# A change to a kernel

A Trainium2 kernel in Tile. Each change is traced through the code before it is run; then its result is given, and at the end why.

## The inputs

The reference program's inputs, by name, type and shape:

~~~text
x: float32 [8, 2048, 256]
adj: int32 [2048, 2048]
L0_gnn_Wq: float32 [256, 256]
L0_gnn_bq: float32 [256]
L0_gnn_Wk: float32 [256, 256]
L0_gnn_bk: float32 [256]
L0_gnn_Wv: float32 [256, 256]
L0_gnn_bv: float32 [256]
L0_gnn_Wo: float32 [256, 256]
L0_gnn_bo: float32 [256]
L0_gnn_gamma: float32 [256]
L0_gnn_beta: float32 [256]
L1_gnn_W: float32 [256, 256]
L1_gnn_a: float32 [128]
~~~

## The kernel

This version passes the check below. Parts that the changes do not touch are left out, as marked.

~~~python
from contextlib import ExitStack
import concourse.bass as bass
import concourse.tile as tile
from concourse import mybir
from concourse.masks import make_identity
from concourse._compat import with_exitstack
F32 = mybir.dt.float32
BF16 = mybir.dt.bfloat16
I32 = mybir.dt.int32
FP8 = mybir.dt.float8e5
AF = mybir.ActivationFunctionType
ALU = mybir.AluOpType
PSUM = bass.MemoryType.PSUM
P = 128
EPS = 1e-5
GONE = -float(2**53)
NEG_MAX = -3.0e38
EDGE = 80.0
FULL = 57344.0
def bcast(ap, axis, n):
    ap = ap.unsqueeze(axis)
    shape = list(ap.shape)
    shape[axis] = n
    return ap.broadcast_to(shape)
def mean_rstd(nc, small, mv, n, tag):
    rstd = small.tile([P, n], F32, tag=tag, name=tag)
    nc.vector.tensor_scalar(rstd, mv[:, :, 1], EPS, None, ALU.add)
    nc.scalar.activation(rstd, rstd, AF.Sqrt)
    nc.vector.reciprocal(rstd, rstd)
    return rstd
def row_stats(nc, small, mv, row):
    st = small.tile([P, 6], F32, tag="st", name="st")
    nc.vector.bn_stats(st, row)
    nc.vector.bn_aggr(mv, st)
# ... lines 35 to 37 left out
):
    nc = tc.nc
    B, N, F = x.shape
    H = 4
    DH = F // H
    QB = 512
    HALF = 2 * QB
    NQB = N // QB
    NKT = N // P
    NCH = N // 256
    NT = QB // P
    FC = F // P
    const = ctx.enter_context(tc.tile_pool(name="const_l", bufs=1))
    big = ctx.enter_context(tc.tile_pool(name="big", bufs=2))
    small = ctx.enter_context(tc.tile_pool(name="small", bufs=2))
    ctx.enter_context(tc.manual_schedule())
    first_layer = ctx.enter_context(ExitStack())
    weights_of = first_layer.enter_context(tc.tile_pool(name="first_e", bufs=10))
    psum = first_layer.enter_context(tc.tile_pool(name="first_psum", bufs=1, space=PSUM))
    rest = []
    def pair(dtype=F32):
        n = QB if dtype == F32 else 2 * QB
        return psum.tile([P, 2, n], dtype, tag="big", name="big", bufs=3)
    def banks(name):
        return [psum.tile([P, QB], F32, tag=f"both{k}", name=name) for k in range(2)]
    def aux(dtype=F32):
        return rest[0] if rest else pair(dtype)[:, 0, :]
    def heads_tile(name, tag, bufs=2):
        return big.tile([P, 2, QB], F32, tag=tag, name=name, bufs=bufs)
    loads = []
    def load(rows, blk):
        xb = big.tile([P, NT, F], F32, tag="x", name="x", bufs=3)
        loads.append((xb, rows[blk * QB : (blk + 1) * QB, :].rearrange("(t p) f -> p t f", p=P)))
        if here[0] < 0 or here[0] >= len(steps) - 1:
            fetch_all()
        return xb
    def fetch_all():
        while loads:
            nc.sync.dma_start(*loads.pop(0))
    def ahead(rows):
        coming = load(rows, 0)
        for blk in range(NQB):
            xb = coming
            if blk + 1 < NQB:
                coming = load(rows, blk + 1)
            yield xb
    power = const.tile([P, 1], F32, tag="power", name="power")
    nc.vector.memset(power, -0.5)
    def norms():
        rstd = small.tile([P, NKT], F32, tag="rstd", name="rstd", bufs=3)
        off = small.tile([P, NKT], F32, tag="off", name="off", bufs=3)
        return rstd, off
    def roots(mv, rstd, off, of):
        nc.gpsimd.tensor_scalar(rstd[:, of], mv[:, of, 1], EPS, None, ALU.add)
        nc.gpsimd.tensor_tensor(rstd[:, of], rstd[:, of], power.broadcast_to([P, of.stop - of.start]), ALU.pow)
        nc.gpsimd.tensor_scalar(off[:, of], mv[:, of, 0], -1.0, None, ALU.mult)
        nc.gpsimd.tensor_tensor(off[:, of], off[:, of], rstd[:, of], ALU.mult)
    def normal(xb, blk, two, norm):
        rstd, off = norm
        hs = []
        for t in (2 * two, 2 * two + 1):
            n = blk * NT + t
            h = big.tile([P, F], F32, tag="h", name="h", bufs=3)
            nc.scalar.activation(
                h, xb[:, t, :], AF.Relu, scale=rstd[:, n : n + 1], bias=off[:, n : n + 1]
            )
            hs.append(h)
        return hs
    def narrow(to, lhsT, rhs, start, stop, columns=range(0, P, 32)):
        for j, n in enumerate(columns):
            nc.tensor.matmul(
                to[32 * j : 32 * j + 32], lhsT[:, n : n + 32], rhs, start=start, stop=stop
            )
    def mixed(t):
        return [256 * c + 64 * t + r for c in range(2) for r in (0, 32)]
    def flip(to, tile):
        nc.tensor.transpose(to, tile, ident)
    def turn(hs, two, hT):
        ps = aux().rearrange("p (t c r) -> p c t r", t=2, c=FC)
        for u in range(2):
            for c in range(FC):
                flip(ps[:, c, u, :], hs[u][:, c * P : (c + 1) * P])
        nc.scalar.copy(
            hT[:, :, two * 256 : (two + 1) * 256].rearrange("p c (t r) -> p c t r", t=2), ps
        )
# ... lines 123 to 140 left out
    def later(k=1):
        n = here[0]
        while here[0] < n + k:
            yield False
    def tick():
        moved = False
        for steps_of in list(quiet):
            got = next(steps_of, quiet)
            if got is quiet:
                quiet.remove(steps_of)
            moved = moved or got is not False
        return moved
    def advance(all_of=True):
        moved = all_of and tick()
        for steps_of in list(aside):
            got = next(steps_of, aside)
            if got is aside:
                aside.remove(steps_of)
            moved = moved or got is not False
            if got is None:
                break
        return moved
    def drain(until=lambda: False):
        while not until() and advance():
            pass
    limit = const.tile([P, NQB, NKT, QB], FP8, tag="limit", name="limit")
    below = const.tile([P, NQB, 2 * NT], F32, tag="below", name="below")
    made = []
    ones = const.tile([P, 32], F32, tag="ones", name="ones")
    nc.vector.memset(ones, 1.0)
    adj_in = [big.tile([P, 1024], I32, tag="kv", name="adj_in", bufs=12) for _ in range(3)]
    masks = [big.tile([P, 1024], BF16, tag=tag, name="masks", bufs=1) for tag in "rs"]
    turned_masks = big.tile([P, 2, 8, P], BF16, tag="c1", name="turned", bufs=1)
    def in_tiles(keys, t):
        return keys.rearrange("p (c t r) -> p t c r", c=2, t=NT)[:, t]
    def limits():
        parts = [(qb, t, half) for qb in range(NQB) for half in range(2) for t in range(NT)]
        def fetch(k):
            qb, t, half = parts[k]
            q0 = qb * QB + t * P
            raw = adj_in[k % 3]
            nc.sync.dma_start(raw, adj[q0 : q0 + P, half * 1024 : (half + 1) * 1024])
            return raw
        def turn_over(k):
            m = masks[k % 2 if k < NT else 0]
            nc.scalar.copy(
                m.rearrange("p (b t c r) -> p b c t r", b=2, t=NT, c=2),
                raws[k].rearrange("p (b c t r) -> p b c t r", b=2, c=2, t=NT),
            )
            nc.sync.dma_start(turned_masks[:, k % 2], m, transpose=True)
        def find_negative(k):
            qb, t, half = parts[k]
            found = below[:, qb, 2 * t + half : 2 * t + half + 1]
            if k < 2 * NT:
                least_of = small.tile([P, 1], I32, tag="bad", name="lowest", bufs=1)
                nc.vector.tensor_reduce(least_of, raws[k], mybir.AxisListType.X, ALU.min)
                nc.vector.tensor_scalar(found, least_of, 0.0, -1.0, ALU.min, ALU.mult)
            else:
                nc.scalar.activation(raws[k], raws[k], AF.Relu, scale=-1.0, accum_out=found)
        def compare(k):
            qb, t, half = parts[k]
            nc.vector.tensor_scalar(
                limit[:, qb, half * 8 : (half + 1) * 8, t * P : (t + 1) * P],
                turned_masks[:, k % 2], 0.0, 0.5, ALU.not_equal, ALU.subtract, saturate=False,
            )
            if t == NT - 1:
                made.append((qb, half))
        raws = [fetch(k) for k in range(3)]
        def turns():
            for k in range(len(parts)):
                turn_over(k)
                find_negative(k)
                if k + 3 < len(parts):
                    raws.append(fetch(k + 3))
                yield
        def compares():
            for k in range(len(parts)):
                compare(k)
                yield
        return turns(), compares()
    qkv, norm_of = {}, {}
    TURN = (3, NCH + 3, 2 * NCH + 3, 3 * NCH + 3)
    ITEMS = {
# ... lines 224 to 227 left out
    def first_of(b):
        return (b - 1) * NQB * NCH
    def slot_of(b, n):
        return n if b != 1 else 9 + (n - 3) * 23 // 29
    def due(b, n, early=0):
        while b and here[0] < first_of(b) + slot_of(b, n) - early:
            yield False
    def turning(b, blk, ready, turned, hTs):
        while len(ready) <= blk:
            yield False
        for two in range(NT // 2):
            yield from due(b, TURN[blk] + two, 1)
            hs = normal(ready[blk], blk, two, norm_of[b])
            yield b == 0 or two == 0
            yield from due(b, TURN[blk] + two)
            if two == 0:
                tag, bufs = {(0, 1): ("kv", 12), (0, 3): ("o", 2)}.get((b, blk), ("hT", 1))
                hTs[blk] = big.tile([P, FC, QB], F32, tag=tag, name="hT", bufs=bufs)
# ... lines 246 to 249 left out
    def item(b, name, blk, hT, qs, ks, vs):
        if name == "v":
            yield from due(b, ITEMS[name][blk])
            r = big.tile([P, NT, F], F32, tag="kv", name="v", bufs=12)
# ... lines 254 to 261 left out
        if name == "q":
            r = big.tile([P, FC, QB], F32, tag="q", name="qT", bufs=4)
        else:
            r = big.tile([P, FC, QB], F32, tag="kv", name="kT", bufs=12)
# ... lines 266 to 284 left out
        def part(name, blk):
            return turning(0, blk, ready, turned, hTs) if name == "t" else item(0, name, blk, hTs[blk], *qkv[0])
# ... lines 287 to 306 left out
    def batch(b):
        qkv[b] = ([], [], [])
        rstd, off = norm_of[b] = norms()
        mv = small.tile([P, NKT, 2], F32, tag="mv", name="mv", bufs=1)
        ready, turned = [], []
        def slot():
            n = here[0]
            while b and here[0] < n + 1:
                yield False
        def statistics():
            for blk in range(NQB):
                while (
                    here[0] < first_of(b) + slot_of(b, TURN[blk]) - (5 if b > 1 else 7) or len(turned) < blk
                    if b
                    else blk > len(turned) + 2
                ):
                    yield False
# ... lines 324 to 346 left out
    PART = {"q": 0.5 / EDGE, "k": 1.0}
    wT, raw_of = {}, {}
    def fetch_weights(name, w, tag):
        raw_of[name] = big.tile([P, FC, F], F32, tag=tag, name="w_raw", bufs=2)
        nc.sync.dma_start(raw_of[name], w.rearrange("(c p) f -> p c f", p=P))
    def turn_weights(name):
        wT[name] = const.tile([P, FC, F], F32, tag=f"w{name}", name=f"w{name}")
        for ic in range(FC):
            ps = aux()[:, :F]
            for oc in range(FC):
                nc.tensor.transpose(
                    ps[:, oc * P : (oc + 1) * P], raw_of[name][:, oc, ic * P : (ic + 1) * P], ident
                )
            nc.scalar.copy(wT[name][:, ic, :], ps)
# ... lines 361 to 363 left out
    for name, v in (("q", bq), ("k", bk)):
        bcol[name] = const.tile([P, FC], F32, tag=f"b{name}", name=f"b{name}")
# ... lines 366 to 371 left out
    for name, v in (("o", bo), ("gamma", gamma), ("beta", beta)):
        brow[name] = const.tile([P, F], F32, tag=f"r{name}", name=f"r{name}")
        nc.sync.dma_start(brow[name], v.partition_broadcast(P))
    bv_col = small.tile([P, 2], F32, tag="bv", name="bv", bufs=1)
# ... lines 376 to 386 left out
    def bias():
        spread_bv = big.tile([P, 2, P], F32, tag="h", name="spread_bv", bufs=3)
        nc.vector.tensor_copy(spread_bv, bcast(bv_col, 2, P))
        yield from later()
        ps = aux()[:, :F]
        for s in range(2):
            nc.tensor.matmul(
                ps, spread_bv[:, s, :], wT["o"][:, s, :], start=(s == 0), stop=(s == 1)
            )
        nc.vector.scalar_tensor_tensor(brow["o"], ps, float(NCH), brow["o"], ALU.mult, ALU.add)
        yield
    both_of = const.tile([P, 32], F32, tag="both_of", name="both_of")
# ... lines 399 to 401 left out
    def scores(qb, blk, t, hp, qs, ks):
# ... lines 403 to 414 left out
        e = weights_of.tile([P, 2, QB], F32, tag="E", name="E")
# ... lines 416 to 419 left out
    def exponential(e):
        nc.scalar.activation(e, e, AF.Exp, scale=0.25 * EDGE)
    def weigh(hp, t, e, v, both):
        for hh in range(2):
            mine = slice((2 * hp + hh) * DH, (2 * hp + hh + 1) * DH)
            for c in range(2):
                own = slice(64 * c, 64 * c + 64)
                nc.tensor.matmul(
                    both[c][64 * hh : 64 * hh + 64, :],
                    v[own, t, mine],
                    e[own, hh, :],
                    start=(t == 0),
                    stop=(t == NT - 1),
                )
    def add_up(added, sums):
        for hh in range(2):
            for half in range(2):
                n = 2 * hh + half
                nc.tensor.matmul(
                    sums[32 * n : 32 * n + 32, :],
                    both_of,
                    added[:, hh, half * 256 : (half + 1) * 256],
                    start=True,
                    stop=True,
                )
    def divide(sums):
        s = big.tile([P, 256], F32, tag="s", name="s", bufs=1)
        nc.scalar.copy(s, sums)
        got = small.tile([P, 16], F32, tag="sum", name="sum")
        nc.sync.dma_start(got, s[0:P:16, :].rearrange("n (j i) -> n j i", i=16))
        return got
    def invert(got):
        nc.vector.reciprocal(got, got)
        held = dram.tile([8, 256], F32, tag="inv", name="inv", bufs=3)
        nc.sync.dma_start(held.rearrange("n (j i) -> (n j) i", i=16), got)
        return held
    def spread(held):
        r = big.tile([P, 2, 2, 256], F32, tag="c0", name="r", bufs=1)
        for hh in range(2):
            nc.sync.dma_start(
                r[64 * hh : 64 * hh + 64].rearrange("p n c q -> p (n c q)"),
                held[4 * hh : 4 * hh + 4, :].rearrange("n q -> (n q)").partition_broadcast(64),
            )
        return r
    def accumulate(acc, both, r, first):
        for c in range(2):
            new = first and c == 0
            ours = both[c].rearrange("p (n q) -> p n q", n=2)
            to = acc.rearrange("p (n q) -> p n q", n=2) if new else ours
            nc.vector.tensor_tensor(to, ours, r[:, :, c, :], ALU.mult)
            if not new:
                nc.vector.tensor_tensor(acc, both[c], acc, ALU.add)
    def finish(b, qb, acc):
# ... lines 473 to 475 left out
        def until(k):
            while here[0] < n + k:
                yield False
# ... lines 479 to 502 left out
        def rest_of():
# ... lines 504 to 507 left out
            o = big.tile([P, NT, F], F32, tag="o", name="o")
# ... lines 509 to 515 left out
            yield True
            while len(made_o) < 2:
                yield False
            mv = small.tile([P, NT, 2], F32, tag="mv2", name="mv2")
# ... lines 520 to 523 left out
            rstd2 = small.tile([P, NT], F32, tag="rstd2", name="rstd2")
            off2 = small.tile([P, NT], F32, tag="off2", name="off2")
# ... lines 526 to 555 left out
    moments = const.tile([P, B, NKT, 2], F32, tag="moments", name="moments")
    least = const.tile([P, B, H], F32, tag="least", name="least")
    spans = const.tile([P, B, 2 * H], F32, tag="spans", name="spans")
    def norm_at(b):
        return moments[:, b, :, 1], moments[:, b, :, 0]
    def sources_of(W, a):
        w = const.tile([P, FC, F], F32, tag="wq", name="w")
        nc.sync.dma_start(w, W.rearrange("(c p) f -> p c f", p=P))
        room = big.tile([P, 4, H, DH], F32, tag="c1", name="room", bufs=1)
# ... lines 565 to 567 left out
        wa = const.tile([P, FC, 32], F32, tag="wa", name="wa")
# ... lines 569 to 580 left out
    def sources(held, h, **place):
        es = []
        for half in range(2):
            e = big.tile([P, HALF], F32, name="es", **place)
            nc.sync.dma_start(
                e,
                held[h, 2 * half : 2 * half + 2]
                .rearrange("b c t r -> (b c t r)")
                .partition_broadcast(P),
            )
            es.append(e)
        return es
    at = [0]
    EVEN = (26, 28, 36, 42, 50, 52, 58, 60), (82, 87, 96, 98, 103, 110, 112, 120)
    PACE = {
# ... lines 596 to 599 left out
    def preparation(b):
        TURNS, SIDES = PACE.get(b, EVEN)
        def pace(n):
            while (
                at[0] < max(b - 2, 0) * H * NKT + n
                if b
                else here[0] < (B - 1) * NQB * NCH + n
            ):
                yield False
        norm = norm_at(b)
        er = const.tile([P, NQB, P], F32, tag="wv", name="er")
        hTs = []
        coming = ahead(x1[b])
        for blk in range(NQB):
# ... lines 614 to 622 left out
            hT = big.tile([P, FC, QB], F32, tag="kv", name="hT1", bufs=12)
# ... lines 624 to 647 left out
        ends = small.tile([P, 2], F32, tag="ends", name="ends")
        nc.vector.tensor_reduce(ends[:, 0:1], er, mybir.AxisListType.XY, ALU.max)
        nc.vector.tensor_reduce(ends[:, 1:2], er, mybir.AxisListType.XY, ALU.min)
        held = dram.tile([2 * H, NQB, 2, NT, P // 2], F32, tag=f"er{b}", name=f"er{b}")
# ... lines 652 to 656 left out
        bounds = dram.tile([P, 2], F32, tag=f"ends{b}", name=f"ends{b}")
        nc.sync.dma_start(bounds, ends)
        yield from pace(TURNS[-1] + 6) if b else later()
        gm = big.tile([P, P, 2], F32, tag="h", name="gm", bufs=3)
# ... lines 661 to 667 left out
        top = small.tile([P, 2 * H], F32, tag="top", name="top")
        low = small.tile([P, 2 * H], F32, tag="bottom", name="bottom")
# ... lines 670 to 672 left out
        off_s = small.tile([P, H], F32, tag="off_s", name="off_s")
        nc.scalar.activation(off_s, top[:, :H], AF.Copy, scale=-0.8)
        off_d = small.tile([P, H], F32, tag="off_d", name="off_d")
# ... lines 676 to 683 left out
        far = small.tile([P, NKT, H], F32, tag="far", name="far")
        nc.vector.scalar_tensor_tensor(far, ed, -0.8, bcast(off_s, 1, NKT), ALU.mult, ALU.add)
        logs = small.tile([P, NKT // 2, 2, H], F32, tag="logs", name="logs", bufs=1)
# ... lines 687 to 690 left out
        quot = small.tile([P, NKT // 2, H], F32, tag="quot", name="quot")
        nc.gpsimd.tensor_tensor(quot, logs[:, :, 0, :], logs[:, :, 1, :], ALU.subtract)
        nc.scalar.activation(far, far, AF.Exp)
        share = small.tile([P, NKT // 2, 2, H], F32, tag="share", name="share")
# ... lines 695 to 700 left out
        qn = []
        flat = share.rearrange("p n s h -> p (n s) h")
        shared[b] = qn, held, off_s, far, quot, flat
        for blk in range(NQB):
            q = big.tile([P, NT, F], F32, tag="kv", name="qn", bufs=12)
            for two in range(2):
                yield from pace(SIDES[2 * blk + two])
                ps = sides(w, two, hTs[blk])
                if b:
                    yield
                n = blk * NT + 2 * two
                nc.vector.tensor_tensor(
                    q[:, 2 * two : 2 * two + 2, :].rearrange("p t (h d) -> p (t h) d", h=H),
                    ps.rearrange("p t (h d) -> p (t h) d", h=H),
                    bcast(flat[:, n : n + 2, :].rearrange("p t h -> p (t h)"), 2, DH),
                    ALU.mult,
                )
                if two == 1:
                    qn.append(q)
                yield True if b else None
    def fill_pair(qb, two):
        mine = limit[:, qb, 2 * two : 2 * two + 2, :]
        nc.scalar.activation(mine, mine, AF.Relu, scale=2.0 * FULL, saturate=False)
    def fill(qb):
        while here[0] < (B - 1) * NQB * NCH + qb * NCH + NCH - 1:
            yield False
        for two in range(NKT // 2):
            fill_pair(qb, two)
            yield True
    def last_batch():
        yield from batch(B - 1)
        aside.append(sources_of(W, a))
        yield from preparation(0)
    aside.append(first_batch)
    accs = {}
    def mask_part():
        next(mask_compares, None)
        next(mask_turns, None)
    def prepared(step):
        b, qb, c = step
        blk, hp = divmod(c, 2)
        drain(lambda: (qb, blk // 2) in made and b in qkv and len(qkv[b][1]) > blk and len(qkv[b][0]) > qb)
        qs, ks, _ = qkv[b]
        for t in range(NT):
            e = scores(qb, blk, t, hp, qs, ks)
            yield e
            exponential(e)
            yield None
    def added(tiles):
        total = heads_tile("add", "add")
        nc.gpsimd.tensor_tensor(total, tiles[0], tiles[1], ALU.add)
        for e in tiles[2:]:
            nc.gpsimd.tensor_tensor(total, total, e, ALU.add)
        return total
    weights, totals, r = {}, {}, None
    ORDER = [(kind, int(t)) for kind, t in "S0 E0 S1 E1 C0 S2 E2 M0 C1 S3 E3 C2 C3 B0 A0".split()]
    for n in range(-2, len(steps)):
        here[0] = n
        if n >= 0:
            b, qb, c = steps[n]
            blk, hp = divmod(c, 2)
            if n == NT:
                aside.append(bias())
            b1 = 1 if n == 1 else b + 2 if (qb, c) == (NQB - 1, NCH - 2) else B
            if b1 < B:
                aside.append(batch(b1) if b1 + 1 < B else last_batch())
            if b == B - 1 and c == NCH - 2 and qb < NQB - 1:
                aside.append(fill(qb))
            drain(lambda: len(qkv[b][2]) > blk)
            both = banks("both")
            v = qkv[b][2][blk]
        coming = prepared(steps[n + 2]) if n + 2 < len(steps) else iter(())
        inside = -1 <= n < len(steps) - 1
        weights[n + 2] = []
        for kind, t in ORDER:
            if kind in "SE":
                weights[n + 2] += [e for e in (next(coming, None),) if e is not None]
            elif kind == "A":
                if inside:
                    sums = pair()[:, 0, :256]
                    add_up(totals.pop(n + 1), sums)
                    got = divide(sums)
            elif kind == "B":
                if 0 <= n < 4:
                    advance(False)
            elif kind == "M":
                mask_part()
            elif n >= 0:
                weigh(hp, t, weights[n][t], v, both)
        weights.pop(n, None)
        if n + 2 < len(steps):
            totals[n + 2] = added(weights[n + 2])
        if n >= 0:
            if c == 0:
                accs[qb] = heads_tile("acc", "acc")
            accumulate(accs[qb][:, hp, :], both, r, blk == 0)
            if c == NCH - 1:
                finish(b, qb, accs[qb])
        held = invert(got) if inside else None
        if n >= 0:
            tick()
        if inside:
            r = spread(held)
        fetch_all()
        for _ in range({-2: 5, 3: 2}.get(n, 3 if n < NQB * NCH else 2)):
            advance(n < 0)
        mask_part()
    inverse_most = const.tile([P, 4 * B], F32, tag="most", name="most")
    def nears(near, es, h, off_s):
        for half in range(2):
            nc.scalar.activation(
                near[:, 2 * half : 2 * half + 2, :].rearrange("p b q -> p (b q)"),
                es[half], AF.Exp, scale=0.8, bias=off_s[:, h : h + 1],
            )
    def clipped(jt, h, near, far):
        e = second_e.tile([P, NQB, QB], F32, tag="e", name="e")
        nc.vector.scalar_tensor_tensor(
            e, near, far[:, jt, h : h + 1], limit[:, :, jt, :], ALU.max, ALU.min
        )
        return e
    def weigh_rows(jt, h, e, qn, acc):
        for part in range(2):
            own = slice(h * DH + 32 * part, h * DH + 32 * part + 32)
            for blk in range(NQB):
                nc.tensor.matmul(
                    acc[part][32 * blk : 32 * blk + 32, :],
                    qn[jt // NT][:, jt % NT, own],
                    e[:, blk, :],
                    start=(jt == 0),
                    stop=(jt == NKT - 1),
                )
    def add_up_rows(jt, blocks, for_sums, den, first, last):
        for blk in range(NQB):
            nc.tensor.matmul(
                den[32 * blk : 32 * blk + 32, :],
                for_sums[:, jt, :],
                blocks[blk],
                start=first,
                stop=last,
            )
    dens = const.tile([P, 2, 32], F32, tag="identb", name="dens")
    nc.gpsimd.memset(dens, 1.0)
    def columns(rows, to, h, of=slice(0, NKT)):
        for blk in range(NQB):
            block = to[blk * QB : (blk + 1) * QB, h * DH : (h + 1) * DH]
            yield (
                rows[32 * blk : 32 * blk + 32, of, :],
                block.rearrange("(j r) d -> r j d", r=32)[:, of, :],
            )
    bad = small.tile([P, 4], F32, tag="bad", name="bad", bufs=1)
    worst = small.tile([P, 4], F32, tag="worst", name="worst", bufs=1)
    BOUNDS = (60.0, ALU.is_gt), (-12.0, ALU.is_lt), (1e26, ALU.is_gt), (0.0, ALU.is_gt)
    def exceeds(k):
        bound, op = BOUNDS[k]
        nc.vector.tensor_scalar(bad[:, k : k + 1], worst[:, k : k + 1], bound, None, op)
    def last_ending(k, acc, den):
        b, h = passes[k]
        xs = big.tile([P, NKT, DH], F32, tag="acc", name="xh")
        for mine, theirs in columns(xs, x1[b], h):
            nc.sync.dma_start(mine, theirs)
        nc.vector.tensor_reduce(worst[:, 0:1], spans, mybir.AxisListType.XY, ALU.max)
        nc.vector.tensor_reduce(worst[:, 1:2], least, mybir.AxisListType.XY, ALU.min)
        nc.vector.tensor_reduce(worst[:, 3:4], below, mybir.AxisListType.XY, ALU.max)
        for n in (0, 1, 3):
            exceeds(n)
        yield
        z = big.tile([P, NKT, 2, 32], F32, tag="add", name="z")
        for part in range(2):
            nc.vector.transpose(z[:, :, part, :], acc[part].rearrange("p (j r) -> p j r", r=32))
        dT = big.tile([P, NKT, 32], F32, tag="hT", name="cT", bufs=1)
        yield
        nc.vector.transpose(dT, den.rearrange("p (j r) -> p j r", r=32))
        r = dens[:, 1, :NKT]
        nc.vector.reciprocal(r, dT[:, :, 0])
        low = big.tile([P, NKT, DH], F32, tag="add", name="low")
        halves = [slice(half * (NKT // 2), (half + 1) * (NKT // 2)) for half in range(2)]
        flat = [[i[:, of, :].rearrange("p n d -> p (n d)") for i in (xs, low)] for of in halves]
        zs = [z[:, of, :, :].rearrange("p n s d -> p (n s d)") for of in halves]
        for of, (_, lh), zh in zip(halves, flat, zs):
            nc.vector.tensor_tensor(
                zh.rearrange("p (n d) -> p n d", d=DH), zh.rearrange("p (n d) -> p n d", d=DH),
                bcast(r[:, of], 2, DH), ALU.mult,
            )
            nc.scalar.activation(lh, zh, AF.Relu, scale=-1.0)
            nc.scalar.activation(lh, lh, AF.Exp, scale=-1.0)
        nc.vector.tensor_reduce(inverse_most[:, k : k + 1], r, mybir.AxisListType.X, ALU.max)
        nc.vector.tensor_reduce(worst[:, 2:3], inverse_most, mybir.AxisListType.X, ALU.max)
        exceeds(2)
        ps = aux()
        nc.tensor.matmul(ps[:1, :4], ones[:, 0:1], bad, start=True, stop=True)
        total = small.tile([1, 1], F32, tag="total", name="total", bufs=1)
        nc.vector.tensor_reduce(total, ps[:1, :4], mybir.AxisListType.X, ALU.add)
        nc.vector.tensor_scalar(verdict, total, 0.0, None, ALU.is_gt)
        for of, (xh, lh), zh in zip(halves, flat, zs):
            nc.vector.scalar_tensor_tensor(lh, zh, 0.0, lh, ALU.max, ALU.add)
            nc.vector.scalar_tensor_tensor(xh, xh, -1.0, lh, ALU.add, ALU.add)
            for n, (mine, theirs) in enumerate(columns(xs, out[b], h, of)):
                (nc.scalar if n % 2 else nc.sync).dma_start(theirs, mine)
        yield
    ENDS = (13, 13, 21, 22, 23, 24)
    LATE = {1: (8, 8, 9, 11, 15, 15)}
    def ending(k, cT, dT):
        b, h = passes[k]
        def due(n):
            times = LATE.get(len(passes) - 1 - k, ENDS)
            while k + 1 < len(passes) and at[0] < (k + 1) * NKT + times[n]:
                yield False
        for blk in range(NQB):
            nc.sync.dma_start(
                dens[32 * blk : 32 * blk + NKT, 0, :],
                dT[32 * blk : 32 * blk + 1, :].rearrange("o (j r) -> o j r", r=32),
            )
        yield True
        yield from due(0)
        nc.vector.transpose(dens[:, 1, :], dens[:, 0, :])
        r = dens[:, 1, :NKT]
        nc.vector.reciprocal(r, r)
        nc.vector.tensor_reduce(inverse_most[:, k : k + 1], r, mybir.AxisListType.X, ALU.max)
        yield from due(1)
        z = big.tile([P, NKT, 2, 32], F32, tag="c0", name="z", bufs=1)
        for part in range(2):
            nc.vector.transpose(
                z[:, :, part, :], cT[:, part, :].rearrange("p (j r) -> p j r", r=32)
            )
        yield True
        xs = big.tile([P, NKT, DH], F32, tag="acc", name="xh")
        for mine, theirs in columns(xs, x1[b], h):
            nc.sync.dma_start(mine, theirs)
        low = big.tile([P, NKT, DH], F32, tag="c1", name="low", bufs=1)
        parts = []
        for half in range(2):
            of = slice(half * (NKT // 2), (half + 1) * (NKT // 2))
            xh, lh = (i[:, of, :].rearrange("p n d -> p (n d)") for i in (xs, low))
            zh = z[:, of, :, :].rearrange("p n s d -> p (n s d)")
            parts.append((xh, zh, lh))
            yield from due(2 + half)
            for n in range(of.start, of.stop):
                nc.scalar.activation(z[:, n, :, :], z[:, n, :, :], AF.Copy, scale=r[:, n : n + 1])
            nc.scalar.activation(lh, zh, AF.Relu, scale=-1.0)
            nc.scalar.activation(lh, lh, AF.Exp, scale=-1.0)
            nc.scalar.activation(zh, zh, AF.Relu)
            nc.scalar.activation(xh, xh, AF.Copy, bias=-1.0)
            yield True
        for half, (xh, zh, lh) in enumerate(parts):
            yield from due(4 + half)
            nc.gpsimd.tensor_tensor(zh, zh, lh, ALU.add)
            nc.gpsimd.tensor_tensor(xh, xh, zh, ALU.add)
            yield True
        for mine, theirs in columns(xs, out[b], h):
            nc.sync.dma_start(theirs, mine)
    LAG = 2
    SINGLE = (3, NKT // 2 - 1)
    first_layer.close()
    second_e = ctx.enter_context(tc.tile_pool(name="second_e", bufs=5))
    psum = ctx.enter_context(tc.tile_pool(name="second_psum", bufs=1, space=PSUM))
    near = psum.tile([P, NQB, QB], F32, tag="near", name="near")
    rest.append(psum.tile([P, QB], F32, tag="rest", name="rest"))
    den = psum.tile([P, QB], F32, tag="den", name="den")
    passes = [(b, h) for b in range(B) for h in range(H)]
    rounds = [(k, jt) for k in range(len(passes)) for jt in range(NKT)]
    drain(lambda: 0 in shared and len(shared[0][0]) == NQB)
    def begun(k, jt):
        b, h = passes[k]
        if k == 0 and jt % 2 == 0:
            fill_pair(NQB - 1, jt // 2)
        if jt == 0:
            nears(near, following.pop(k), h, shared[b][2])
        return clipped(jt, h, near, shared[b][3])
    def scaled(k, jt, e):
        b, h = passes[k]
        ts = []
        for half in range(2):
            t = heads_tile("t", "q", 4)
            nc.scalar.activation(
                t, e[:, 2 * half : 2 * half + 2, :], AF.Copy,
                scale=shared[b][4][:, jt // 2, h : h + 1],
            )
            ts.append(t)
        return ts
    ready = [begun(*rounds[0]), begun(*rounds[1])]
    due, acc = [], None
    ts = scaled(0, 0, ready[0])
    for s, (k, jt) in enumerate(rounds):
        here[0] = len(steps) + s // 4
        at[0] = s
        b, h = passes[k]
        qn, held, off_s, far, quot, share = shared[b]
        if s + 2 < len(rounds):
            ready.append(begun(*rounds[s + 2]))
        now = ready.pop(0)
        if jt == 1:
            for_sums = big.tile([P, NKT, 32], F32, tag="sr"[k % 2], name="for_sums", bufs=1)
            nc.scalar.copy(for_sums, bcast(share[:, :, h], 2, 32))
        if jt == 0:
            drain(lambda: len(qn) == NQB)
            acc = banks("acc1")
            if k == 0:
                aside.append(preparation(1))
        if (k, jt) == (2, 6) or jt == 6 and h == 1 and 0 < b < B - 2:
            aside.append(preparation(b + 2))
        if jt == 2 and k + 1 < len(passes):
            b1, h1 = passes[k + 1]
            drain(lambda: b1 in shared)
            following[k + 1] = sources(shared[b1][1], h1, tag="add")
        weigh_rows(jt, h, now, qn, acc)
        m = jt // 2
        if m in SINGLE:
            due.append((s, jt, [now[:, blk, :] for blk in range(NQB)]))
        elif jt % 2 == 0:
            if jt:
                ts = scaled(k, jt, now)
        else:
            for half in range(2):
                nc.gpsimd.tensor_tensor(
                    ts[half], ts[half], now[:, 2 * half : 2 * half + 2, :], ALU.add
                )
            due.append((s + LAG, jt, [ts[blk // 2][:, blk % 2, :] for blk in range(NQB)]))
        if s == len(rounds) - 5:
            last = last_ending(k, acc, den)
            next(last)
        if s == len(rounds) - 1:
            next(last)
        elif jt == NKT - 1:
            cT = big.tile([P, 2, QB], F32, tag="hT", name="cT", bufs=1)
            for part in range(2):
                nc.scalar.copy(cT[:, part, :], acc[part])
            ts = scaled(k + 1, 0, ready[0])
        for entry in [entry for entry in due if entry[0] <= s]:
            due.remove(entry)
            _, j, blocks = entry
            add_up_rows(j, blocks, for_sums, den, j == 1, j == NKT - 1)
        if jt == NKT - 1 and s + 1 < len(rounds):
            dT = const.tile([P, QB], F32, tag="wk", name="dT")
            nc.scalar.copy(dT, den)
            aside.insert(0, ending(k, cT, dT))
        advance()
    drain()
    for _ in last:
        pass
@with_exitstack
def gat_layer(ctx, tc, x1, adj, W, a, out, ident):
    nc = tc.nc
    B, N, F = out.shape
    H = 4
    D = F // H
    BLK = 512
    NB = N // BLK
    NT = BLK // P
    NI = N // P
    FC = F // P
    const = ctx.enter_context(tc.tile_pool(name="a_const", bufs=1))
    rows = ctx.enter_context(tc.tile_pool(name="a_rows", bufs=5))
    wide = ctx.enter_context(tc.tile_pool(name="a_wide", bufs=3))
    work = ctx.enter_context(tc.tile_pool(name="a_work", bufs=2))
    small = ctx.enter_context(tc.tile_pool(name="a_small", bufs=4))
    ps_big = ctx.enter_context(tc.tile_pool(name="a_ps_big", bufs=2, space=PSUM))
    ps_pj = ctx.enter_context(tc.tile_pool(name="a_ps_pj", bufs=1, space=PSUM))
    ps_o = ctx.enter_context(tc.tile_pool(name="a_ps_o", bufs=2, space=PSUM))
    def load_x(b, blk):
        xb = rows.tile([P, NT, F], F32, tag="x", name="x")
        nc.sync.dma_start(
            xb, x1[b][blk * BLK : (blk + 1) * BLK, :].rearrange("(t p) f -> p t f", p=P)
        )
        return xb
    first = [load_x(0, blk) for blk in range(NB)]
    w_sb = const.tile([P, FC, F], F32, tag="w", name="w")
    nc.sync.dma_start(w_sb, W.rearrange("(c p) f -> p c f", p=P))
    a_src = const.tile([P, 2], F32, tag="a_src", name="a_src")
    nc.vector.memset(a_src, 0.0)
    a_col = const.tile([P, 1], F32, tag="a_col", name="a_col")
    for hh in range(2):
        own = slice(hh * D, (hh + 1) * D)
        nc.sync.dma_start(a_src[own, hh : hh + 1], a[:D].unsqueeze(1))
        nc.sync.dma_start(a_col[own, :], a[D:].unsqueeze(1))
    a_dst = const.tile([P, P], F32, tag="a_dst", name="a_dst")
    nc.vector.tensor_copy(a_dst, a_col.broadcast_to([P, P]))
    mask = []
    for i in range(NI):
        raw = wide.tile([P, N], I32, tag="wide", name="adj_in")
        nc.sync.dma_start(raw, adj[i * P : (i + 1) * P, :])
        m = const.tile([P, N], BF16, tag=f"mask{i}", name=f"mask{i}")
        nc.vector.tensor_scalar(m, raw, 0.0, GONE, ALU.is_le, ALU.mult)
        mask.append(m)
    def pj():
        return ps_pj.tile([P, 1024], F32, tag="pj", name="pj")
    def project(xb):
        mv = small.tile([P, NT, 2], F32, tag="mv", name="mv", bufs=2)
        for t in range(NT):
            row_stats(nc, small, mv[:, t, :], xb[:, t, :])
        rstd = mean_rstd(nc, small, mv, NT, "rstd")
        ps = pj().rearrange("p (c f) -> p c f", c=2)
        for t in range(NT):
            h = work.tile([P, F], F32, tag="h", name="h")
            nc.vector.tensor_scalar(h, xb[:, t, :], mv[:, t, 0:1], 0.0, ALU.subtract, ALU.max)
            nc.scalar.activation(h, h, AF.Copy, scale=rstd[:, t : t + 1])
            for c in range(FC):
                nc.tensor.transpose(
                    ps[:, c, t * P : (t + 1) * P], h[:, c * P : (c + 1) * P], ident
                )
        hT = work.tile([P, FC, BLK], F32, tag="hT", name="hT", bufs=1)
        nc.scalar.copy(hT, ps)
        ps = pj().rearrange("p (t f) -> p t f", t=NT)
        for t in range(NT):
            for ic in range(FC):
                nc.tensor.matmul(
                    ps[:, t, :],
                    hT[:, ic, t * P : (t + 1) * P],
                    w_sb[:, ic, :],
                    start=(ic == 0),
                    stop=(ic == FC - 1),
                )
        qn = rows.tile([P, NT, F], F32, tag="qn", name="qn", bufs=7)
        nc.vector.tensor_copy(qn, ps)
        ps = pj().rearrange("p (c f) -> p c f", c=2)
        for oc in range(FC):
            for ic in range(FC):
                nc.tensor.matmul(
                    ps[:, oc, :],
                    w_sb[:, ic, oc * P : (oc + 1) * P],
                    hT[:, ic, :],
                    start=(ic == 0),
                    stop=(ic == FC - 1),
                )
        qT = rows.tile([P, FC, BLK], F32, tag="qT", name="qT", bufs=4)
        nc.scalar.copy(qT, ps)
        ps = pj()[:, : NT * H].rearrange("p (t h) -> p t h", h=H)
        for t in range(NT):
            for oc in range(FC):
                nc.tensor.matmul(
                    ps[:, t, 2 * oc : 2 * oc + 2],
                    qT[:, oc, t * P : (t + 1) * P],
                    a_src,
                    start=True,
                    stop=True,
                )
        es = small.tile([P, NT, H], F32, tag="es", name="es", bufs=8)
        nc.vector.tensor_scalar(es, ps, 0.8, None, ALU.mult)
        return xb, qn, qT, es
    def destinations(h, blocks):
        own = slice((h % 2) * D, (h % 2 + 1) * D)
        ed = work.tile([P, N], F32, tag="ed", name="ed")
        ed02 = work.tile([P, N], F32, tag="ed02", name="ed02")
        for two in range(NB // 2):
            ps = pj()
            for k in range(2):
                nc.tensor.matmul(
                    ps[:, k * BLK : (k + 1) * BLK],
                    a_dst[own, :],
                    blocks[2 * two + k][2][own, h // 2, :],
                    start=True,
                    stop=True,
                )
            cols = slice(two * 1024, (two + 1) * 1024)
            nc.vector.tensor_copy(ed[:, cols], ps)
            nc.scalar.activation(ed02[:, cols], ps, AF.Copy, scale=0.2)
        return ed, ed02
    def attend(h, i, ed, ed02, blocks):
        es = blocks[i // NT][3]
        e = wide.tile([P, N], F32, tag="wide", name="e")
        nc.vector.scalar_tensor_tensor(
            e, ed, es[:, i % NT, h : h + 1], ed02, ALU.add, ALU.max
        )
        top = small.tile([P, 1], F32, tag="top", name="top")
        nc.vector.tensor_tensor_reduce(
            e, e, mask[i], 1.0, NEG_MAX, ALU.add, ALU.max, top
        )
        nc.vector.tensor_scalar(top, top, -1.0, None, ALU.mult)
        return e, top
    def exponentials(e, top):
        den = small.tile([P, 1], F32, tag="den", name="den")
        nc.scalar.activation(e, e, AF.Exp, bias=top, accum_out=den)
        return den
    def turn(e):
        eT = []
        for half in range(2):
            ps = ps_big.tile([P, 8, P], F32, tag="eT", name="eT_ps")
            for k in range(8):
                j = half * 8 + k
                nc.tensor.transpose(ps[:, k, :], e[:, j * P : (j + 1) * P], ident)
            t = wide.tile([P, 8, P], F32, tag="eT", name="eT")
            nc.scalar.copy(t, ps)
            eT.append(t)
        return eT
    def weigh(h, eT, blocks):
        ps = ps_o.tile([P, D], F32, tag="o", name="o_ps")
        for j in range(NI):
            nc.tensor.matmul(
                ps,
                eT[j // 8][:, j % 8, :],
                blocks[j // NT][1][:, j % NT, h * D : (h + 1) * D],
                start=(j == 0),
                stop=(j == NI - 1),
            )
        return ps
    def finish(b, h, i, ps, den, blocks):
        r = small.tile([P, 1], F32, tag="r", name="r")
        nc.vector.reciprocal(r, den)
        lo = small.tile([P, D], F32, tag="lo", name="lo", bufs=2)
        hi = small.tile([P, D], F32, tag="hi", name="hi", bufs=2)
        nc.vector.tensor_scalar(lo, ps, r, 0.0, ALU.mult, ALU.min)
        nc.vector.tensor_scalar(hi, ps, r, 0.0, ALU.mult, ALU.max)
        nc.scalar.activation(lo, lo, AF.Exp)
        nc.gpsimd.tensor_scalar(lo, lo, -1.0, None, ALU.add)
        nc.gpsimd.tensor_tensor(hi, hi, lo, ALU.add)
        xb = blocks[i // NT][0]
        mine = xb[:, i % NT, h * D : (h + 1) * D]
        nc.gpsimd.tensor_tensor(mine, mine, hi, ALU.add)
# ... lines 1208 to 1213 left out
    steps = [(h, i) for h in range(H) for i in range(NI)]
    last = len(steps) - 1
    for b in range(B):
        eds = {0: destinations(0, blocks)}
# ... lines 1218 to 1221 left out
        for n, (h, i) in enumerate(steps):
# ... lines 1223 to 1233 left out
            if h == H - 1 and i in (5, 9, 13) and b + 1 < B:
                following.append(project(load_x(b + 1, len(following))))
            e, den = e1, den1
        finish(b, *steps[last], *weighed, blocks)
        if b + 1 < B:
            following.append(project(load_x(b + 1, len(following))))
        blocks = following
@with_exitstack
# ... lines 1242 to 1245 left out
):
    nc = tc.nc
    B, N, F = x.shape
    const = ctx.enter_context(tc.tile_pool(name="const", bufs=1))
    dram = ctx.enter_context(tc.tile_pool(name="dram", bufs=1, space=bass.MemoryType.DRAM))
    ident = const.tile([P, P], F32, tag="ident", name="ident")
    make_identity(nc, ident)
    x1 = [dram.tile([N, F], F32, tag=f"x1_{b}", name=f"x1_{b}") for b in range(B)]
    verdict = const.tile([1, 1], I32, tag="verdict", name="verdict")
# ... lines 1255 to 1257 left out
    with tc.If(nc.values_load(verdict, min_val=0, max_val=1) != 0):
        gat_layer(tc, x1, adj, W, a, out, ident)
_INS = [
# ... lines 1261 to 1263 left out
_OUTS = [((8, 2048, 256), "float32")]
def kernel(**inputs):
# ... lines 1266 to 1272 left out
    for name in _INS:
        v = _np.ascontiguousarray(inputs[name])
        arrays[f"in_{name}_dram"] = v
        args.append(
            nc.dram_tensor(
# ... lines 1278 to 1280 left out
    for i, (shape, dtype) in enumerate(_OUTS):
        dt = _mybir.dt.from_np(_np.dtype(dtype))
        args.append(nc.dram_tensor(f"out_{i}_dram", shape, dt, kind="ExternalOutput").ap())
    with _tile.TileContext(nc) as tc:
        adj_preln_kernel(tc, *args)
    r = _run(nc, [arrays], core_ids=[0])
    got = tuple(r.results[0][f"out_{i}_dram"] for i in range(len(_OUTS)))
    return got[0]
~~~

## The check

Each version is built for the chip and then run in the instruction-level simulator with its race detector on. The run must end, and the outputs must be finite and agree with the reference within bounds. A version can fail by a data race, a semaphore race, a deadlock, NaN or inf, wrong values, a read of memory that it has not written, or a refusal by the build. The simulator fills memory that was never written with NaN and refuses most reads of bytes that still belong to an earlier tile. Tile gives a tile its slot at its first write; tiles of one tag take their slots in the order in which the code first writes them, while other ready work may be reordered; a deadlock over slots is found when the kernel is built.

## Change 1, to the kernel above

~~~diff
--- before.py
+++ after.py
@@ -898,7 +898,7 @@
                 (nc.scalar if n % 2 else nc.sync).dma_start(theirs, mine)
         yield
     ENDS = (13, 13, 21, 22, 23, 24)
-    LATE = {1: (8, 8, 9, 11, 15, 15)}
+    LATE = {1: (4, 4, 6, 7, 11, 12)}
     def ending(k, cT, dT):
         b, h = passes[k]
         def due(n):
@@ -1004,7 +1004,7 @@
             following[k + 1] = sources(shared[b1][1], h1, tag="add")
         weigh_rows(jt, h, now, qn, acc)
         m = jt // 2
-        if m in SINGLE:
+        if m in SINGLE or (k, m) == (len(passes) - 1, NKT // 2 - 2):
             due.append((s, jt, [now[:, blk, :] for blk in range(NQB)]))
         elif jt % 2 == 0:
             if jt:
~~~

### Trace

1. Hunk 1 changes `LATE[1]` from `(8, 8, 9, 11, 15, 15)` to `(4, 4, 6, 7, 11, 12)`. It moves one `ending`'s steps, which touch `dens`, `z` (tag c0, bufs 1), `xs` (tag acc, 2 bufs) and `low` (tag c1, bufs 1). Hunk 2 sends one more row pair of the last pass into the direct `due.append`; it touches `ts` (tag q), `now` (second_e, 5 bufs), `for_sums` and the bank of `den`.

2. Numbers: B = 8 and H = 4 give 32 passes, k = 0..31; NKT = 16, so there are 512 rounds. Pass 30 is s = 480..495 and pass 31 is s = 496..511. `LATE.get(len(passes) - 1 - k, ENDS)` with key 1 selects k = 30 only; k = 29 keeps `ENDS = (13, 13, 21, 22, 23, 24)`.

3. Hunk 2: is the denominator still summed correctly? Now (k, m) = (31, 6), so jt = 12 and 13. Each enters with its own jt, and `add_up_rows` uses `for_sums[:, jt, :]`, the share of that row tile, as m = 3 and m = 7 do. No `scaled` call and no Pool add run for this pair, so nothing half-built is read.

4. Order into `den`: j = 1 is due at jt = 3 and carries `first`. Later, 12 goes at jt = 12, then 11 (due 11 + LAG = 13) and 13 at jt = 13, then 14 and 15. The `last` flag stays on j = 15, which is final. The `now` tiles are read in the same round as `weigh_rows` reads them, so second_e is held no longer by PE. Hunk 2 is sound.

5. Hunk 1: when does `ending(29)` use its buffers? Its base is (k+1)*16 = 480. At s = 493 it writes `dens[:, 1, :]` and z29. The scalar work on z29 has `due(2)` at s = 501 and `due(3)` at s = 502. The Pool adds reading z29 come at s = 503 and 504, and the output DMA at s = 505. So `ending(29)` is still alive well into pass 31.

6. `ending(30)` has base 496. It enters at s = 495 through `aside.insert(0, ending(k, cT, dT))`, so it sits ahead of `ending(29)`. `advance` steps both in that order each round, since only a `None` breaks and these yield True or False. Before the change: `due(0)` = `due(1)` = 504, after both activation halves of 29; its own activations start at 505, after the Pool adds of 504. Of pass 30's work on `z`, only the transposes at 504 precede, in emission, the last Pool add on z29, and that add needs nothing from z30.

7. After the change: at s = 500, `ending(30)` emits `nc.vector.transpose(dens[:, 1, :], dens[:, 0, :])` and the reciprocal, then writes z30 with `nc.vector.transpose`. Tag c0 has one buffer. Is z29 free? Its readers are emitted at 501 to 504, so z30's first write must await those readers.

8. Could the wait still be met, as at 504 before the change? Follow the scalar queue. At s = 501, `ending(30)` loads `xs` and stops at `due(2)` = 502; `ending(29)` emits its first half. At s = 502, `ending(30)` is stepped first and emits `nc.scalar.activation(z[:, n, :, :], ...)` on z30; only then does `ending(29)` emit its second half on z29.

9. The PSUM page of the Trainium skill states ScalarE's queue is strict FIFO. The z30 activation waits for VectorE's transposes into z30. Those wait for z29's slot, released only after the second-half activations of z29, which stand behind the z30 activation on ScalarE, and after the Pool adds that follow them. The cycle closes: VectorE waits for ScalarE, ScalarE for VectorE. `tc.manual_schedule()` suggests the written order is kept.

10. A second cycle has the same shape: `low` (c1, bufs 1) of 30 is first written on ScalarE at 502, while `low` of 29 is still to be read by Pool at 503 and 504 and by its second-half activations, which stand behind that write.

11. `dens` is one const tile. The r of pass 29 is read by `scale=r[:, n : n + 1]` at 501 and 502, but r of pass 30 overwrote it at 500. Even without the cycle, head (7, 1) would be divided by the denominators of head (7, 2): wrong values.

12. Remaining places: `xs` of 30 follows that of 28, whose output went out at s = 489, so tag acc is free. `last_ending` writes its `xs` at s = 507, after 29's DMA at 505. Tag hT is read out earlier, which only helps.

13. Weighing: hunk 2 closes. Hunk 1 overlaps two endings on one-buffer tags and on `dens`. The slot cycle is expected to stop the build before any value could be compared; wrong values from `dens` rank second, should the scheduler reorder ScalarE's work. The forecast is a deadlock over tags c0 and c1.

Verdict before the run: it deadlocks (chance of passing: 3 in 100).

### Result

The version deadlocked.

~~~text
DeadlockException: Deadlock detected!
Tile z_37294 (needed by I-37295, InstStreamTranspose from kernel.py::922) is waiting for a slot of tag 'c0' of pool 'big' (bufs=1); all of that tag's slots are held by z_37165.
If the tiles on a line above must be live at the same time, raise bufs= for their tag or give some of them another tag.
  line 1284, in kernel: with _tile.TileContext(nc) as tc:
~~~

## Trying a fix

Steps 7 to 9 found it: `z_37294`, first written by I-37295, is pass 30's `z`; `z_37165` is pass 29's, holding the single `c0` slot. Pass 29 must finish before round 500, which also cures steps 10 and 11; earlier times for pass 29 keep the change.

~~~diff
--- before.py
+++ after.py
@@ -899,5 +899,5 @@
         yield
     ENDS = (13, 13, 21, 22, 23, 24)
-    LATE = {1: (4, 4, 6, 7, 11, 12)}
+    LATE = {1: (4, 4, 6, 7, 11, 12), 2: (8, 8, 9, 11, 15, 15)}
     def ending(k, cT, dT):
         b, h = passes[k]
~~~

Key 2 selects pass 29: transposes at 488, activations at 489 and 491, Pool adds at 495 and 496, output at 497, all before pass 30's 500. The risk moves to pass 28, whose last adds fall at 487 and 488, but that spacing copies the original pair's. `dens` is read by pass 28 at 485 and 486, before 488. No tile is added; an unseen dependence in the left-out lines remains. Chance of passing: 90 in 100.

The patched version passed the check.

The run confirms that the three rows pass together: `ENDS`, key 2 and key 1. The patched version was not run on a chip. The patch cures the fault and keeps every setting of the change; it gives up pass 29's later ending, whose output was issued at round 505 and is now issued at 497. That pass 29 "must finish before round 500" asks more than the code does: its reads of `r` must come before round 500, but a Pool add on its `z` may follow the newer transposes, as one did at 504 in the kernel above.

## Why change 1 failed

The deciding rule is that an in-order engine must not meet a use of the newer tile while an older tile's remaining readers, which hold the only slot, stand behind it. It comes from `bufs=1` in the code and from the written order that `tc.manual_schedule()` keeps on ScalarE, whose queue the PSUM page calls strict FIFO. Before the change, `LATE = {1: (8, 8, 9, 11, 15, 15)}` put pass 30's activations at 505 and 507, after all of pass 29's.

On a chip. The build stops while the instructions are being ordered, so no program exists and nothing reaches a chip.

The trace in hindsight. The forecast was right, and steps 7 to 9 decided it. Step 9 rested partly on a guess, "`tc.manual_schedule()` suggests the written order is kept"; the stop fits it. Step 10's second cycle on `low` and step 11's overwritten `dens` follow from the code but were not run. The patched version has neither: pass 30 rewrites `r` at 500, after pass 29's reads at 489 and 491, and first writes its `low` at 502, after the Pool adds of 495 and 496.

To carry over. When a change moves one staged generator's steps earlier than those of the generator before it, tabulate both by round and by order within a round. For each tag whose slots are all held, check that no remaining reader of the older tile stands behind a use of the newer tile on an in-order engine, or waits for work that does. For a shared tile such as `dens`, check that the older values are read, in program order, before they are overwritten.
